# Output stage of the attention phase on GpSimd: residual sum moved to its own pair of buffers, and the wait for the output store moved with the final add

A Trainium2 kernel in raw Bass, reviewed for correctness before it was run.

## The reference

~~~python
import numpy as np
import jax
import jax.numpy as jnp
def _softmax(x, axis=-1):
    return jax.nn.softmax(x, axis=axis)
def _gelu(x):
    return jax.nn.gelu(x, approximate=True)
def _silu(x):
    return jax.nn.silu(x)
def _sigmoid(x):
    return jax.nn.sigmoid(x)
def _layernorm(x, axis=-1, eps=1e-05):
    m = jnp.mean(x, axis=axis, keepdims=True)
    v = jnp.var(x, axis=axis, keepdims=True)
    return (x - m) / jnp.sqrt(v + eps)
def _scatter_add(tgt, idx, src, axis=0):
    return tgt.at[idx].add(src)
def _segment_sum(src, seg, n):
    return jax.ops.segment_sum(src, seg, n)
kernel_name = 'mk_cond_resid_d2_seqx_r4_178309'
def setup_inputs(seed: int=0):
    np.random.seed(seed)
    _w = jnp.asarray
    def _rec_inputs():
        import jax
        import jax.numpy as jnp
        _rk = jax.random.key(seed)
        x = 8.748e-05 + 1 * jax.random.normal(jax.random.fold_in(_rk, 1), (128, 64, 512), jnp.float32)
        _lenS = 64 - jax.random.randint(jax.random.fold_in(_rk, 7), (128,), 0, max(1, 64 // 4) + 1, jnp.int32)
        _lenS2 = 64 - jax.random.randint(jax.random.fold_in(_rk, 8), (128,), 0, max(1, 64 // 4) + 1, jnp.int32)
        cond_2048 = -9.80646e-05 + 1.00041 * jax.random.normal(jax.random.fold_in(_rk, 11), (128, 512), jnp.float32)
        return (x, cond_2048)
    x, cond_2048 = _rec_inputs()
    def _L0_cond_setup():
        import jax, jax.numpy as jnp
        import numpy as np
        DT = 0.01
        EPSILON = 0.08
        ALPHA = 0.7
        BETA = 0.8
        CLAMP = 20.0
        B, T, N = (64, 128, 512)
        def _derivative(q, p, drive, coupling, bias):
            i_couple = jnp.tanh(q) @ coupling.T
            dq = q - q ** 3 / 3.0 - p + drive + i_couple + bias
            dp = EPSILON * (q + ALPHA - BETA * p)
            return (dq, dp)
        def _rk4_step(q, p, drive, coupling, bias):
            dq1, dp1 = _derivative(q, p, drive, coupling, bias)
            dq2, dp2 = _derivative(q + 0.5 * DT * dq1, p + 0.5 * DT * dp1, drive, coupling, bias)
            dq3, dp3 = _derivative(q + 0.5 * DT * dq2, p + 0.5 * DT * dp2, drive, coupling, bias)
            dq4, dp4 = _derivative(q + DT * dq3, p + DT * dp3, drive, coupling, bias)
            q_next = q + DT / 6.0 * (dq1 + 2 * dq2 + 2 * dq3 + dq4)
            p_next = p + DT / 6.0 * (dp1 + 2 * dp2 + 2 * dp3 + dp4)
            q_next = jnp.clip(q_next, -CLAMP, CLAMP)
            p_next = jnp.clip(p_next, -CLAMP, CLAMP)
            return (q_next, p_next)
        key = jax.random.key(seed)
        k1, k2, k3, k4 = jax.random.split(key, 4)
        return {'q0': jax.random.normal(k1, (B, N), dtype=jnp.float32), 'p0': jax.random.normal(k2, (B, N), dtype=jnp.float32), 'input_drive_seq': jax.random.normal(k3, (B, T, N), dtype=jnp.float32), 'coupling': jax.random.normal(k4, (N, N), dtype=jnp.float32) * 0.01, 'bias': jnp.zeros((N,), dtype=jnp.float32)}
    _L0_cond_all = _L0_cond_setup()
    _L0_cond_in = {k: v for k, v in _L0_cond_all.items() if k in ('coupling', 'bias')}
    del _L0_cond_all
    def _L1_cond_setup():
        import jax, jax.numpy as jnp
        import numpy as np
        HEADS = 16
        EPS = 1e-06
        def _rms_norm(x, g):
            xf = x.astype(jnp.float32)
            y = xf * jax.lax.rsqrt(jnp.mean(xf * xf, axis=-1, keepdims=True) + EPS)
            return y.astype(x.dtype) * g
        key = jax.random.key(seed)
        ks = jax.random.split(key, 6)
        b, n, dim, emb_dim = (4, 512, 512, 512)
        d_head = dim // HEADS
        return {'x': jax.random.normal(ks[0], (b, n, dim), jnp.float32), 'emb': jax.random.normal(ks[1], (b, 1, emb_dim), jnp.float32), 'W_emb': jax.random.normal(ks[2], (emb_dim, 2 * dim), jnp.float32) * emb_dim ** (-0.5), 'b_emb': jnp.zeros((2 * dim,), jnp.float32), 'g_norm': jnp.ones((dim,), jnp.float32), 'W_qkv': jax.random.normal(ks[3], (dim, 3 * dim), jnp.float32) * dim ** (-0.5), 'g_q': jnp.ones((d_head,), jnp.float32), 'g_k': jnp.ones((d_head,), jnp.float32), 'W_out': jax.random.normal(ks[4], (dim, dim), jnp.float32) * dim ** (-0.5)}
    _L1_cond_all = _L1_cond_setup()
    _L1_cond_in = {k: v for k, v in _L1_cond_all.items() if k in ('W_emb', 'b_emb', 'g_norm', 'W_qkv', 'g_q', 'g_k', 'W_out')}
    del _L1_cond_all
    return {'x': x, 'cond_2048': cond_2048, 'L0_cond_coupling': _L0_cond_in['coupling'], 'L0_cond_bias': _L0_cond_in['bias'], 'L1_cond_W_emb': _L1_cond_in['W_emb'], 'L1_cond_b_emb': _L1_cond_in['b_emb'], 'L1_cond_g_norm': _L1_cond_in['g_norm'], 'L1_cond_W_qkv': _L1_cond_in['W_qkv'], 'L1_cond_g_q': _L1_cond_in['g_q'], 'L1_cond_g_k': _L1_cond_in['g_k'], 'L1_cond_W_out': _L1_cond_in['W_out']}
def reference(x, cond_2048, L0_cond_coupling, L0_cond_bias, L1_cond_W_emb, L1_cond_b_emb, L1_cond_g_norm, L1_cond_W_qkv, L1_cond_g_q, L1_cond_g_k, L1_cond_W_out):
    import jax
    import jax.numpy as jnp
    def _L0_cond_ref(q0, p0, input_drive_seq, coupling, bias):
        import jax, jax.numpy as jnp
        import numpy as np
        DT = 0.01
        EPSILON = 0.08
        ALPHA = 0.7
        BETA = 0.8
        CLAMP = 20.0
        B, T, N = (64, 128, 512)
        def _derivative(q, p, drive, coupling, bias):
            i_couple = jnp.tanh(q) @ coupling.T
            dq = q - q ** 3 / 3.0 - p + drive + i_couple + bias
            dp = EPSILON * (q + ALPHA - BETA * p)
            return (dq, dp)
        def _rk4_step(q, p, drive, coupling, bias):
            dq1, dp1 = _derivative(q, p, drive, coupling, bias)
            dq2, dp2 = _derivative(q + 0.5 * DT * dq1, p + 0.5 * DT * dp1, drive, coupling, bias)
            dq3, dp3 = _derivative(q + 0.5 * DT * dq2, p + 0.5 * DT * dp2, drive, coupling, bias)
            dq4, dp4 = _derivative(q + DT * dq3, p + DT * dp3, drive, coupling, bias)
            q_next = q + DT / 6.0 * (dq1 + 2 * dq2 + 2 * dq3 + dq4)
            p_next = p + DT / 6.0 * (dp1 + 2 * dp2 + 2 * dp3 + dp4)
            q_next = jnp.clip(q_next, -CLAMP, CLAMP)
            p_next = jnp.clip(p_next, -CLAMP, CLAMP)
            return (q_next, p_next)
        drive_tbn = jnp.swapaxes(input_drive_seq, 0, 1)
        def scan_fn(carry, drive):
            q, p = carry
            q, p = _rk4_step(q, p, drive, coupling, bias)
            return ((q, p), q)
        (_, _), q_trace_tbn = jax.lax.scan(scan_fn, (q0, p0), drive_tbn)
        return jnp.swapaxes(q_trace_tbn, 0, 1)
    def _L1_cond_ref(x, emb, W_emb, b_emb, g_norm, W_qkv, g_q, g_k, W_out):
        import jax, jax.numpy as jnp
        import numpy as np
        HEADS = 16
        EPS = 1e-06
        def _rms_norm(x, g):
            xf = x.astype(jnp.float32)
            y = xf * jax.lax.rsqrt(jnp.mean(xf * xf, axis=-1, keepdims=True) + EPS)
            return y.astype(x.dtype) * g
        b, n, dim = x.shape
        h = HEADS
        d = dim // h
        scale_shift = emb @ W_emb + b_emb
        scale, shift = jnp.split(scale_shift, 2, axis=-1)
        xn = _rms_norm(x, g_norm) * (1.0 + scale) + shift
        qkv = xn @ W_qkv
        qkv = qkv.reshape(b, n, 3, h, d)
        q, k, v = jnp.moveaxis(qkv, 2, 0)
        q = jnp.swapaxes(q, 1, 2)
        k = jnp.swapaxes(k, 1, 2)
        v = jnp.swapaxes(v, 1, 2)
        q = _rms_norm(q, g_q)
        k = _rms_norm(k, g_k)
        logits = jnp.einsum('bhqd,bhkd->bhqk', q, k) * d ** (-0.5)
        attn = jax.nn.softmax(logits, axis=-1)
        o = jnp.einsum('bhqk,bhkd->bhqd', attn, v)
        o = jnp.swapaxes(o, 1, 2).reshape(b, n, dim)
        return o + o @ W_out
    x = x + _L0_cond_ref(cond_2048, cond_2048, x, L0_cond_coupling, L0_cond_bias)
    x = x + _L1_cond_ref(x, cond_2048[:, None, :], L1_cond_W_emb, L1_cond_b_emb, L1_cond_g_norm, L1_cond_W_qkv, L1_cond_g_q, L1_cond_g_k, L1_cond_W_out)
    return x
_drawn_inputs = setup_inputs
def setup_inputs(seed=0):
    import zlib
    import numpy as np
    out = dict(_drawn_inputs(seed))
    spreads = {'L0_cond_bias': (0.0, 0.1),
     'L1_cond_b_emb': (0.0, 0.1),
     'L1_cond_g_norm': (1.0, 0.2),
     'L1_cond_g_q': (1.0, 0.6),
     'L1_cond_g_k': (1.0, 0.6)}
    factors = {}
    for name, (base, spread) in spreads.items():
        noise = np.random.default_rng([zlib.crc32(name.encode()), seed]).standard_normal(out[name].shape)
        drawn = base * np.exp(spread * noise) if base else spread * noise
        out[name] = jnp.asarray(drawn.astype(out[name].dtype))
    for name, factor in factors.items():
        out[name] = (out[name] * factor).astype(out[name].dtype)
    return out
~~~

## The kernel before

This version passed the check below.

Parts that the change does not touch are left out, as marked.

~~~python
from contextlib import ExitStack
import numpy as np
import concourse.bass as bass
from concourse import mybir
F32 = mybir.dt.float32
F32R = mybir.dt.float32r
I32 = mybir.dt.int32
ALU = mybir.AluOpType
ACT = mybir.ActivationFunctionType
AX = mybir.AxisListType
P = 128
DT, EPSILON, ALPHA, BETA, CLAMP = 0.01, 0.08, 0.7, 0.8, 20.0
HEADS, EPS = 16, 1e-6
STAGES = 4
P_SHIFT = ALPHA / BETA
def rk4_weights():
    q1, q2, q3, q4, p, drive = np.eye(6)
    half = 0.5 * DT
    def dp(q, p_stage):
        return EPSILON * (q - BETA * p_stage)
    p2 = p + half * dp(q1, p)
    p3 = p + half * dp(q2, p2)
    p4 = p + DT * dp(q3, p3)
    p_next = p + DT / 6.0 * (dp(q1, p) + 2 * dp(q2, p2) + 2 * dp(q3, p3) + dp(q4, p4))
    base = [
        q1 + half * (drive - p),
        q1 + half * (drive - p2),
        q1 + DT * (drive - p3),
        (q2 + 2 * q3 + q4 - q1) / 3.0 + DT / 6.0 * (drive - p4),
    ]
    step = [half, half, DT, DT / 6.0]
    return step, [[float(v) for v in b] for b in base], [float(v) for v in p_next]
def fhn_attention_kernel(nc, x, cond, coupling, bias, w_emb, b_emb, g_norm, w_qkv, g_q, g_k, w_out, out):
    B, T, N = x.shape
    C = N // P
    D = N // HEADS
    HG = P // D
    G = HEADS // HG
    HP = HEADS // 2
    PAIRS = B * T // P
    assert B == P and 2 * T == P and C * P == N and G == C
    A_STEP, BASE, P_NEXT = rk4_weights()
    Q1, Q2, Q3, Q4, PP, DR = range(6)
    NEWTON_STEPS = 3
    ROOT_OPS = 4 + 3 * NEWTON_STEPS
    COMBOS = 11
    x1_scratch = nc.dram_tensor("x1_scratch", (B, T, N), F32, kind="Internal").ap()
    qk_scratch = nc.dram_tensor("qk_scratch", (B, T, 2 * N), F32, kind="Internal").ap()
    v_scratch = nc.dram_tensor("v_scratch", (B, 2, T, N), F32, kind="Internal").ap()
    with ExitStack() as ctx:
        def sb(name, shape, dt=F32):
            return ctx.enter_context(nc.sbuf_tensor(name, shape, dt))
        def sem(name):
            return ctx.enter_context(nc.semaphore(name))
        psum = ctx.enter_context(nc.psum_tensor("psum", [P, 8, 512], F32))
        ps_couple, ps_qT, ps_cube, ps_tanh, ps_xnT = (psum[:, n, :] for n in range(5))
        ps_qkv = [psum[:, 5 + n, :] for n in range(3)]
        ps_QT, ps_KT, ps_O, ps_Y = psum[:, 0, :], psum[:, 1, :], psum[:, 6, :], psum[:, 7, :]
        ps_S = psum[:, 2:4, :].rearrange("p a n -> p (a n)")
        ps_PT = psum[:, 4:6, :].rearrange("p a n -> p (a n)")
        ident = sb("ident", [P, P])
        bias_row = sb("bias_row", [P, N])
        gs_row = sb("gs_row", [P, N])
        shift_row = sb("shift_row", [P, N])
        emb_bias = sb("emb_bias", [P, 2 * N])
        gq_col = sb("gq_col", [P, 1])
        gk_col = sb("gk_col", [P, 1])
        gqk_col = sb("gqk_col", [P, 1])
        condT = sb("condT", [P, C, P])
        stage_w = sb("stage_w", [P, C, 3 * N])
        wout_f32 = sb("wout_f32", [P, C, N])
        couple_hi = sb("couple_hi", [P, C, N], F32R)
        couple_lo = sb("couple_lo", [P, C, N], F32R)
        wqkv_hi = sb("wqkv_hi", [P, C, 3 * N], F32R)
        wqkv_lo = sb("wqkv_lo", [P, C, 3 * N], F32R)
        wout_hi = sb("wout_hi", [P, C, N], F32R)
        wout_lo = sb("wout_lo", [P, C, N], F32R)
        q = [sb(f"q{s + 1}", [P, N]) for s in range(STAGES)]
        p_state = sb("p_state", [P, N])
        p_sum = sb("p_sum", [P, N])
        qraw = sb("qraw", [P, N])
        b_term = sb("b_term", [P, N])
        tanh_hi = sb("tanh_hi", [P, N], F32R)
        tanh_lo = sb("tanh_lo", [P, N], F32R)
        x_in = [sb(f"x_in{k}", [P, N]) for k in range(2)]
        drive = sb("drive", [P, N])
        drive_s = [sb(f"drive_s{n}", [P, N]) for n in range(3)]
        q1_s = [sb(f"q1_s{s}", [P, N]) for s in range(1, STAGES)]
        base_all = sb("base_all", [P, STAGES * N])
        base = [base_all[:, s * N:(s + 1) * N] for s in range(STAGES)]
        p_s3 = sb("p_s3", [P, N])
        p_s = [base[0], base[1], base[2], p_s3[:, :]]
        x1 = sb("x1", [P, N])
        sq_dump = condT[:, :, :].rearrange("p c n -> p (c n)")
        sumsq = sb("sumsq", [P, 1])
        sumsq_eps = sb("sumsq_eps", [P, 1])
        minus_half = sb("minus_half", [P, 1])
        eps_col = sb("eps_col", [P, 1])
        rms = sb("rms", [P, 1])
        xg = sb("xg", [P, N])
        xn = sb("xn", [P, N])
        xnT_hi = sb("xnT_hi", [P, C, P], F32R)
        xnT_lo = sb("xnT_lo", [P, C, P], F32R)
        head_sum = sb("head_sum", [P, 2 * HEADS])
        head_eps = sb("head_eps", [P, 2 * HEADS])
        head_half = sb("head_half", [P, 2 * HEADS])
        head_rms = sb("head_rms", [P, 2 * HEADS])
        head_tmp = sb("head_tmp", [P, 2 * HEADS])
        qk_row = sb("qk_row", [P, 2 * N])
        v_row = sb("v_row", [P, 2, N])
        staged = stage_w[:, :, :].rearrange("p c n -> p (c n)")
        staged_out = wout_f32[:, :, :].rearrange("p c n -> p (c n)")
        qk_in = [staged[:, 2 * k * N:2 * (k + 1) * N] for k in range(2)]
        v_in = [staged[:, (4 + 2 * k) * N:(6 + 2 * k) * N].rearrange("p (b n) -> p b n", b=2) for k in range(2)]
        qk_sq = v_row[:, :, :].rearrange("p e n -> p (e n)")
        qk_norm = qk_row
        KT_diag = staged[:, 8 * N:12 * N].rearrange("p (g b h k) -> p g b h k", g=G, b=2, h=HG)
        PT = base_all[:, 0:2 * N].rearrange("p (h n) -> p h n", h=HP)
        shifted = base_all[:, 2 * N:4 * N].rearrange("p (h k) -> p h k", h=HEADS)
        probs = staged_out[:, 0:2 * N].rearrange("p (h k) -> p h k", h=HEADS)
        y_row = [staged_out[:, (2 + k) * N:(3 + k) * N] for k in range(2)]
        x1_in = [sb(f"x1_in{k}", [P, N]) for k in range(2)]
        QT = sb("QT", [P, G, P])
        neg_max = sb("neg_max", [P, HEADS])
        row_sum = sb("row_sum", [P, HEADS])
        row_rcp = sb("row_rcp", [P, HEADS])
        o_row, y_copy, oT_hi, oT_lo = xn, xg, xnT_hi, xnT_lo
        cond_in, couple_in, wqkv_in, wout_in, wemb_in, rows_in, gcols_in = (
            sem(n) for n in ("cond_in", "couple_in", "wqkv_in", "wout_in", "wemb_in", "rows_in", "gcols_in"))
        ident_zero, ident_ready, zeros_ready = sem("ident_zero"), sem("ident_ready"), sem("zeros_ready")
        coupT_ready, coup_hi_ready, coup_split = sem("coupT_ready"), sem("coup_hi_ready"), sem("coup_split")
        condT_done, condT_copied = sem("condT_done"), sem("condT_copied")
        emb_done, emb_read, emb_step = sem("emb_done"), sem("emb_read"), sem("emb_step")
        wqkv_hi_ready, wqkv_split = sem("wqkv_hi_ready"), sem("wqkv_split")
        wout_hi_ready, wout_split = sem("wout_hi_ready"), sem("wout_split")
        bias_ready, gqk_ready, gqk_step = sem("bias_ready"), sem("gqk_ready"), sem("gqk_step")
        q_ready, qT_ready, tanh_hi_ready, tanh_ready, tanh_lo_ready, coupled = (
            sem(n) for n in ("q_ready", "qT_ready", "tanh_hi_ready", "tanh_ready", "tanh_lo_ready", "coupled"))
        sq_ready, cube_ready, b_ready, combos = sem("sq_ready"), sem("cube_ready"), sem("b_ready"), sem("combos")
        drive_ready, drive_s_ready, p_s_ready, q1_s_ready = (
            sem(n) for n in ("drive_ready", "drive_s_ready", "p_s_ready", "q1_s_ready"))
        pd_ready, base_ready, qk_copied = sem("pd_ready"), sem("base_ready"), sem("qk_copied")
        x_loaded = [sem(f"x_loaded{k}") for k in range(2)]
        x1_ready, x1_stored, sumsq_ready, rms_ready, xg_ready, xn_ready, xnT_ready = (
            sem(n) for n in ("x1_ready", "x1_stored", "sumsq_ready", "rms_ready", "xg_ready", "xn_ready", "xnT_ready"))
        xnT_hi_ready, xnT_lo_ready, qkv_done = sem("xnT_hi_ready"), sem("xnT_lo_ready"), sem("qkv_done")
        half_ready, sumsq_eps_ready = sem("half_ready"), sem("sumsq_eps_ready")
        v_ready, qk_stored, v_stored = sem("v_ready"), sem("qk_stored"), sem("v_stored")
        qk_loaded, v_loaded, x1_loaded, y_stored = (
            [sem(f"{n}{k}") for k in range(2)] for n in ("qk_loaded", "v_loaded", "x1_loaded", "y_stored"))
        QKT_ready, QT_copied, KT_copied, S_ready, max_ready, shifted_ready, probs_ready = (
            sem(n) for n in ("QKT_ready", "QT_copied", "KT_copied", "S_ready", "max_ready", "shifted_ready", "probs_ready"))
        qk_sq_ready, qk_sum_ready, qk_root, qkn_ready = (
            sem(n) for n in ("qk_sq_ready", "qk_sum_ready", "qk_root", "qkn_ready"))
        sum_ready, rcp_ready, PT_ready, PT_copied, O_ready, o_ready, oT_ready = (
            sem(n) for n in ("sum_ready", "rcp_ready", "PT_ready", "PT_copied", "O_ready", "o_ready", "oT_ready"))
        oT_hi_ready, oT_lo_ready, Y_ready, Y_copied, resid_ready, y_ready = (
            sem(n) for n in ("oT_hi_ready", "oT_lo_ready", "Y_ready", "Y_copied", "resid_ready", "y_ready"))
        coupling_nat = stage_w[:, :, 0:N]
        wemb_nat = stage_w[:, :, N:3 * N]
        wqkv_nat = stage_w[:, :, :]
        def rows(t):
            return bass.ds(t, 1)
        block = ctx.enter_context(nc.Block())
        @block.sync
        def _(sp):
            sp.dma_start(coupling_nat, coupling.rearrange("(c n) m -> n c m", c=C)).then_inc(couple_in, 16)
            sp.dma_start(q[1][:, :], cond).then_inc(cond_in, 16)
            sp.dma_start(x_in[0][:, :], x[:, 0, :]).then_inc(x_loaded[0], 16)
            sp.dma_start(x_in[1][:, :], x[:, 1, :]).then_inc(x_loaded[1], 16)
            sp.dma_start(bias_row[:, :], bias.partition_broadcast(P)).then_inc(rows_in, 16)
            sp.dma_start(gs_row[:, :], g_norm.partition_broadcast(P)).then_inc(rows_in, 16)
            sp.dma_start(emb_bias[:, :], b_emb.partition_broadcast(P)).then_inc(rows_in, 16)
            sp.dma_start(wemb_nat, w_emb.rearrange("(c p) n -> p c n", c=C)).then_inc(wemb_in, 16)
            sp.dma_start(wout_f32[:, :, :], w_out.rearrange("(c p) n -> p c n", c=C)).then_inc(wout_in, 16)
            for h in range(HG):
                sp.dma_start(gq_col[h * D:(h + 1) * D, :], g_q.unsqueeze(1)).then_inc(gcols_in, 16)
                sp.dma_start(gk_col[h * D:(h + 1) * D, :], g_k.unsqueeze(1)).then_inc(gcols_in, 16)
            sp.wait_ge(coupT_ready, C)
            sp.wait_ge(emb_done, 2)
            sp.dma_start(wqkv_nat, w_qkv.rearrange("(c p) n -> p c n", c=C)).then_inc(wqkv_in, 16)
            def load_x(t, k):
                sp.wait_ge(x1_ready, t - 1)
                sp.dma_start(x_in[k][:, :], x[:, rows(t), :].rearrange("b o n -> b (o n)")).then_inc(x_loaded[k], 16)
            def store_x1(t):
                sp.wait_ge(x1_ready, t + 1)
                sp.dma_start(x1_scratch[:, rows(t), :].rearrange("b o n -> b (o n)"), x1[:, :]).then_inc(x1_stored, 16)
            def store_qk(t):
                sp.wait_ge(qk_copied, t + 1)
                sp.dma_start(qk_scratch[:, rows(t), :].rearrange("b o n -> b (o n)"), qk_row[:, :]).then_inc(qk_stored, 16)
            def store_v(t):
                sp.wait_ge(v_ready, t + 1)
                sp.dma_start(v_scratch[:, :, rows(t), :].rearrange("b e o n -> b e (o n)"), v_row[:, :, :]).then_inc(v_stored, 16)
            def step(t, k, ahead=True):
                if ahead:
                    load_x(t + 1, 1 - k)
                store_x1(t - 1)
                store_qk(t - 2)
                store_v(t - 2)
            load_x(2, 0)
            store_x1(0)
            with sp.Fori(1, T // 2 - 1) as m:
                for k in range(2):
                    step(m * 2 + k, k)
            step(T - 2, 0)
            step(T - 1, 1, ahead=False)
            store_x1(T - 1)
            for t in (T - 2, T - 1):
                store_qk(t)
                store_v(t)
            x1_tok = x1_scratch.rearrange("(i b) t n -> i (b t) n", b=2)
            qk_tok = qk_scratch.rearrange("(i b) t n -> i (b t) n", b=2)
            v_tok = v_scratch.rearrange("(i b) e t n -> i (e t) b n", b=2)
            y_tok = out.rearrange("(i b) t n -> i (b t) n", b=2)
            def tile_of(a, i):
                return a[bass.ds(i, 1)]
            def load_qk(i, k):
                sp.dma_start(qk_in[k], tile_of(qk_tok, i).rearrange("o p n -> (o p) n")).then_inc(qk_loaded[k], 16)
            def load_vx(i, k):
                sp.dma_start(v_in[k], tile_of(v_tok, i).rearrange("o p b n -> (o p) b n")).then_inc(v_loaded[k], 16)
                sp.dma_start(x1_in[k][:, :], tile_of(x1_tok, i).rearrange("o p n -> (o p) n")).then_inc(x1_loaded[k], 16)
            def store_y(i, k):
                sp.wait_ge(y_ready, i + 1)
                sp.dma_start(tile_of(y_tok, i).rearrange("o p n -> (o p) n"), y_row[k]).then_inc(y_stored[k], 16)
            def refill_qk(i, k):
                sp.wait_ge(qkn_ready, i - 1)
                load_qk(i, k)
            sp.wait_ge(qk_stored, 16 * T)
            load_qk(0, 0)
            load_qk(1, 1)
            sp.wait_ge(v_stored, 16 * T)
            sp.wait_ge(x1_stored, 16 * T)
            load_vx(0, 0)
            refill_qk(2, 0)
            refill_qk(3, 1)
            def steady(i, k, qk=True, first=False, store=True):
                if qk:
                    refill_qk(i + 4, k)
                if not first:
                    sp.wait_ge(O_ready, i)
                    sp.wait_ge(resid_ready, i)
                load_vx(i + 1, 1 - k)
                if store:
                    store_y(i - 2, k)
            steady(0, 0, first=True, store=False)
            steady(1, 1, store=False)
            with sp.Fori(1, PAIRS // 2 - 2) as m:
                for k in range(2):
                    steady(m * 2 + k, k)
            for i in range(PAIRS - 4, PAIRS - 1):
                steady(i, i % 2, qk=False)
            for i in range(PAIRS - 3, PAIRS):
                store_y(i, i % 2)
            for k in range(2):
                sp.wait_ge(y_stored[k], 16 * (PAIRS // 2))
        @block.tensor
        def _(pe):
# ... lines 258 to 274 left out
            PRODUCTS = [(a, w, c) for a, w in ((xnT_hi, wqkv_hi), (xnT_hi, wqkv_lo), (xnT_lo, wqkv_hi)) for c in range(C)]
# ... lines 276 to 313 left out
            BEFORE, AFTER = (5, 5, 5, 5), (5, 2, 5, 4)
            FIRST = (BEFORE[2] + AFTER[2] + BEFORE[3] + AFTER[3], 36 - BEFORE[1] - AFTER[1], 0, BEFORE[2] + AFTER[2])
# ... lines 316 to 336 left out
            step(1, True, False, True)
            with pe.Fori(1, T // 2 - 1) as m:
                for k in range(2):
                    step(m * 2 + k, True, True, True)
# ... lines 341 to 379 left out
            def transpose_o(i):
                pe.wait_ge(o_ready, i + 1)
                for c in range(C):
                    mm = pe.transpose(ps_O[:, c * P:(c + 1) * P], o_row[:, c * P:(c + 1) * P], ident[:, :])
                mm.then_inc(oT_ready, 1)
            def project_out(i, fresh=False):
                if not fresh:
                    pe.wait_ge(Y_copied, i)
                for j, (a, w) in enumerate(((oT_hi, wout_hi), (oT_hi, wout_lo), (oT_lo, wout_hi))):
                    if j == 0:
# ... lines 390 to 394 left out
                mm.then_inc(Y_ready, 1)
            def pair(i, k, m, first=False, fresh=False, score=True, qk=True):
                if score:
                    scores(i + 1)
# ... lines 399 to 401 left out
                if not first:
                    project_out(i - 1, fresh)
                transpose_o(i)
                if score:
# ... lines 406 to 412 left out
            pe.wait_ge(wout_split, 1)
            pair(0, 0, 0, first=True)
            pair(1, 1, 0, fresh=True)
            with pe.Fori(1, PAIRS // 2 - 1) as m:
                for k in range(2):
                    pair(m * 2 + k, k, m)
            pair(PAIRS - 2, 0, PAIRS // 2 - 1, qk=False)
            pair(PAIRS - 1, 1, PAIRS // 2 - 1, score=False, qk=False)
            project_out(PAIRS - 1)
        @block.scalar
        def _(act):
# ... lines 424 to 517 left out
            step(3, False, True, True)
            with act.Fori(2, T // 2 - 1) as m:
                for k in range(2):
                    step(m * 2 + k, False, True, True)
# ... lines 522 to 556 left out
            def copy_Y(i, first=False):
                act.wait_ge(Y_ready, i + 1)
                if not first:
                    act.wait_ge(y_ready, i)
                act.activation(y_copy[:, :], ps_Y, ACT.Copy).then_inc(Y_copied, 1)
            def pair(i, k, m, score=True, qk=True, square=True, first=False, fresh=False):
                if score:
                    exp(i + 1)
# ... lines 565 to 572 left out
                if not first:
                    copy_Y(i - 1, fresh)
            square_qk(0, 0, 0, first=True)
            square_qk(1, 1, 0)
# ... lines 577 to 585 left out
            square_qk(3, 1, 1)
            pair(0, 0, 0, first=True)
            pair(1, 1, 0, fresh=True)
            with act.Fori(1, PAIRS // 2 - 2) as m:
                for k in range(2):
                    pair(m * 2 + k, k, m)
            for i in range(PAIRS - 4, PAIRS - 2):
                pair(i, i % 2, i // 2, square=False)
            pair(PAIRS - 2, 0, 0, qk=False, square=False)
            pair(PAIRS - 1, 1, 0, score=False, qk=False, square=False)
            copy_Y(PAIRS - 1)
        @block.vector
        def _(dve):
            stt = dve.scalar_tensor_tensor
            def cube(n, src):
                dve.wait_ge(sq_ready, n + 1)
                stt(ps_cube, ps_cube, -3.0, src, ALU.add, ALU.mult).then_inc(cube_ready, 1)
            def tanh_split(n):
                dve.wait_ge(tanh_ready, n + 1)
                dve.tensor_tensor(tanh_lo[:, :], ps_tanh, tanh_hi[:, :].bitcast(F32), ALU.subtract).then_inc(tanh_lo_ready, 1)
            def b_of(n, s):
                dve.wait_ge(cube_ready, n + 1)
                stt(b_term[:, :], ps_cube, -A_STEP[s] / 3.0, base[s][:, :], ALU.mult, ALU.add).then_inc(b_ready, 1)
            def combine(dst, src, w, add):
                return stt(dst[:, :], src[:, :], w, add[:, :], ALU.mult, ALU.add)
            def next_q(n, s, dst, done):
                dve.wait_ge(b_ready, n + 1)
                dve.wait_ge(coupled, n + 1)
                stt(dst[:, :], ps_couple, A_STEP[s], b_term[:, :], ALU.mult, ALU.add).then_inc(done, 1)
            def norm_x(t):
                dve.wait_ge(rms_ready, t + 1)
# ... lines 617 to 623 left out
            dve.tensor_copy(q[0][:, :], q[1][:, :]).then_inc(q_ready, 1)
            dve.tensor_scalar(p_state[:, :], q[1][:, :], -P_SHIFT, None, ALU.add).then_inc(combos, 1)
            dve.wait_ge(rows_in, 48)
            dve.tensor_scalar(bias_row[:, :], bias_row[:, :], -P_SHIFT, None, ALU.add).then_inc(bias_ready, 1)
            for c in range(C):
                dve.wait_ge(coup_hi_ready, c + 1)
                dve.tensor_tensor(couple_lo[:, c, :], psum[:, c, :], couple_hi[:, c, :].bitcast(F32), ALU.subtract).then_inc(coup_split, 1)
            dve.wait_ge(emb_done, 2)
            dve.tensor_tensor(shift_row[:, :], psum[:, 6, :], emb_bias[:, N:2 * N], ALU.add).then_inc(emb_read, 1)
            dve.tensor_tensor(emb_bias[:, 0:N], psum[:, 5, :], emb_bias[:, 0:N], ALU.add).then_inc(emb_read, 1)
            dve.wait_ge(emb_read, 2)
            stt(gs_row[:, :], emb_bias[:, 0:N], 1.0, gs_row[:, :], ALU.add, ALU.mult).then_inc(emb_step, 1)
            dve.wait_ge(emb_step, 1)
            dve.tensor_scalar(gs_row[:, :], gs_row[:, :], float(np.sqrt(N)), None, ALU.mult).then_inc(emb_step, 1)
# ... lines 638 to 706 left out
            dve.tensor_tensor(wout_lo[:, :, :], wout_f32[:, :, :], wout_hi[:, :, :].bitcast(F32), ALU.subtract).then_inc(wout_split, 1)
            with dve.Fori(1, T // 2) as m:
                for k in range(2):
                    step(m * 2 + k, True)
            norm_x(T - 1)
            split_xnT(T - 1)
            def sum_qk(i):
                dve.wait_ge(qk_sq_ready, i + 1)
                dve.tensor_reduce(head_sum[:, :], qk_sq.rearrange("p (h d) -> p h d", d=D), AX.X, ALU.add).then_inc(qk_sum_ready, 1)
            def head_root(i, lo=0, hi=ROOT_OPS):
                r0 = ROOT_OPS * i
                for j in range(lo, hi):
                    if j == 0:
                        dve.wait_ge(qk_sum_ready, i + 1)
                        o = dve.tensor_scalar(head_eps[:, :], head_sum[:, :], D * EPS, None, ALU.add)
                    elif j == 1:
                        o = dve.tensor_scalar(head_half[:, :], head_sum[:, :], D * EPS, -0.5, ALU.add, ALU.mult)
                    elif j == 2:
                        dve.wait_ge(qk_root, r0 + 1)
                        o = dve.tensor_scalar(head_tmp[:, :].bitcast(I32), head_eps[:, :].bitcast(I32), 1, None,
                                              ALU.logical_shift_right)
                    elif j == 3:
# ... lines 729 to 731 left out
                        o = dve.tensor_scalar(head_rms[:, :].bitcast(I32), head_tmp[:, :].bitcast(I32), -1.0,
                                              float(0x5F3759DF), ALU.mult, ALU.add)
                    else:
                        dve.wait_ge(qk_root, r0 + j)
# ... lines 736 to 739 left out
                        else:
                            o = stt(head_rms[:, :], head_tmp[:, :], 1.5, head_rms[:, :], ALU.add, ALU.mult)
                    o.then_inc(qk_root, 1)
            S = ps_S.rearrange("p (h k) -> p h k", k=T)
# ... lines 744 to 748 left out
            def shift(i, half):
                h = halves[half]
                dve.wait_ge(max_ready, 2 * i + half + 1)
                dve.tensor_tensor(shifted[:, h, :], S[:, h, :], neg_max[:, h].unsqueeze(2).to_broadcast([P, HP, T]),
                                  ALU.add).then_inc(shifted_ready, 1)
            def sum_probs(i):
                dve.wait_ge(probs_ready, 2 * i + 2)
                dve.tensor_reduce(row_sum[:, :], probs[:, :, :], AX.X, ALU.add).then_inc(sum_ready, 1)
            def invert_sum(i):
                dve.wait_ge(sum_ready, i + 1)
                dve.reciprocal(row_rcp[:, :], row_sum[:, :]).then_inc(rcp_ready, 1)
            def norm_o(i, first=False):
                dve.wait_ge(rcp_ready, i + 1)
                dve.wait_ge(O_ready, i + 1)
                if not first:
                    dve.wait_ge(resid_ready, i)
                dve.tensor_tensor(o_row[:, :].rearrange("p (h d) -> p h d", d=D), ps_O.rearrange("p (h d) -> p h d", d=D),
                                  row_rcp[:, :].unsqueeze(2).to_broadcast([P, HEADS, D]), ALU.mult).then_inc(o_ready, 1)
            def split_oT(i):
                dve.wait_ge(oT_hi_ready, i + 1)
                flat = "p c n -> p (c n)"
                dve.tensor_tensor(oT_lo[:, :, :].rearrange(flat), ps_O, oT_hi[:, :, :].bitcast(F32).rearrange(flat),
                                  ALU.subtract).then_inc(oT_lo_ready, 1)
            def pair(i, score=True, root=True, total=True, first=False):
                def small(lo, hi):
                    if root:
                        head_root(i + 3, lo, hi)
                if score:
                    row_max(i + 1, 0)
                    small(0, 2)
                    row_max(i + 1, 1)
                    small(2, 3)
                    shift(i + 1, 0)
                    small(3, 4)
                    shift(i + 1, 1)
                    small(4, 5)
                norm_o(i, first)
                small(5, 6)
                if score:
                    sum_probs(i + 1)
                    small(6, 7)
                    invert_sum(i + 1)
                small(7, ROOT_OPS)
                split_oT(i)
                if total:
                    sum_qk(i + 4)
            sum_qk(0)
            head_root(0)
            sum_qk(1)
            head_root(1)
            for half in range(2):
                row_max(0, half)
                shift(0, half)
            sum_qk(2)
            head_root(2)
            sum_probs(0)
            invert_sum(0)
            sum_qk(3)
            pair(0, first=True)
            with dve.Fori(1, PAIRS - 4) as i:
                pair(i)
            pair(PAIRS - 4, total=False)
            pair(PAIRS - 3, root=False, total=False)
            pair(PAIRS - 2, root=False, total=False)
            pair(PAIRS - 1, score=False, root=False, total=False)
        @block.gpsimd
        def _(pool):
            def add(dst, a, b):
                return pool.tensor_tensor(dst[:, :], a[:, :], b[:, :], ALU.add)
            def add_p(t, s, first=False):
                if s == 0:
                    pool.wait_ge(drive_s_ready, t + 1)
                if s == 3 and not first:
                    pool.wait_ge(b_ready, 4 * t)
                pool.wait_ge(p_s_ready, 4 * t + s + 1)
                pool.tensor_tensor(base[s], drive_s[(0, 0, 1, 2)[s]][:, :], p_s[s], ALU.add).then_inc(pd_ready, 1)
            def add_q1(t, s):
                if s == 0:
                    pool.wait_ge(q_ready, 4 * t + 1)
                    src = q[0]
                else:
                    pool.wait_ge(q1_s_ready, 3 * t + s)
                    src = q1_s[s - 1]
                pool.wait_ge(pd_ready, 4 * t + s + 1)
                add(base[s], base[s], src).then_inc(base_ready, 1)
            def make_drive(t, k, m, first=False):
                pool.wait_ge(x_loaded[k], 16 * m + 16)
                if not first:
                    pool.wait_ge(drive_s_ready, t)
                add(drive, x_in[k], bias_row).then_inc(drive_ready, 1)
            def make_x1(t, k, first=False):
                pool.wait_ge(q_ready, 4 * t + 5)
                if not first:
                    pool.wait_ge(x1_stored, 16 * t)
                add(x1, x_in[k], q[0]).then_inc(x1_ready, 1)
            def rms_x(t, first=False):
                pool.wait_ge(sumsq_ready, t + 1)
                if first:
                    pool.wait_ge(half_ready, 2)
                pool.tensor_tensor(sumsq_eps[:, :], sumsq[:, :], eps_col[:, :], ALU.add).then_inc(sumsq_eps_ready, 1)
                pool.wait_ge(sumsq_eps_ready, t + 1)
                pool.tensor_tensor(rms[:, :], sumsq_eps[:, :], minus_half[:, :], ALU.pow).then_inc(rms_ready, 1)
            def shift_x(t, first=False):
                pool.wait_ge(xg_ready, t + 1)
                if not first:
                    pool.wait_ge(xnT_ready, t)
                add(xn, xg, shift_row).then_inc(xn_ready, 1)
            pool.memset(ident[:, :], 0.0).then_inc(ident_zero, 1)
            pool.wait_ge(ident_zero, 1)
            pool.affine_select(out=ident[:, :], in_=ident[:, :], compare_op=ALU.not_equal, fill=1.0,
                               base=0, pattern=[[-1, P]], channel_multiplier=1).then_inc(ident_ready, 1)
            pool.memset(minus_half[:, :], -0.5).then_inc(half_ready, 1)
            pool.memset(eps_col[:, :], N * EPS).then_inc(half_ready, 1)
            pool.wait_ge(bias_ready, 1)
            make_drive(0, 0, 0, first=True)
            add_p(0, 0)
            add_p(0, 1)
            pool.memset(v_row[:, :, :], 0.0).then_inc(zeros_ready, 1)
            def step(t, k, m, last, fill_one, x_first=False):
                add_q1(t, 0)
                if fill_one:
                    make_x1(t - 1, 1 - k, x_first)
                add_q1(t, 1)
                if fill_one:
                    rms_x(t - 1, x_first)
                add_p(t, 2)
                add_q1(t, 2)
                if fill_one:
                    if x_first:
                        pool.wait_ge(emb_read, 2)
                    shift_x(t - 1, x_first)
                add_p(t, 3, first=not fill_one)
                add_q1(t, 3)
                if not last:
                    make_drive(t + 1, 1 - k, m + k)
                    add_p(t + 1, 0)
                    add_p(t + 1, 1)
            step(0, 0, 0, False, False)
            step(1, 1, 0, False, True, x_first=True)
            pool.wait_ge(wqkv_split, 1)
            pool.memset(KT_diag[:, :, :, :, :], 0.0).then_inc(zeros_ready, 1)
            with pool.Fori(1, T // 2 - 1) as m:
                for k in range(2):
                    step(m * 2 + k, k, m, False, True)
            step(T - 2, 0, T // 2 - 1, False, True)
            step(T - 1, 1, T // 2 - 1, True, True)
            make_x1(T - 1, 1)
            rms_x(T - 1)
            shift_x(T - 1)
            def residual(i, k, m, fresh=False):
                pool.wait_ge(o_ready, i + 1)
                pool.wait_ge(x1_loaded[k], 16 * m + 16)
                if not fresh:
                    pool.wait_ge(y_stored[k], 16 * m)
                pool.tensor_tensor(y_row[k], o_row[:, :], x1_in[k][:, :], ALU.add).then_inc(resid_ready, 1)
            def add_y(i, k):
                pool.wait_ge(resid_ready, i + 1)
                pool.wait_ge(Y_copied, i + 1)
                pool.tensor_tensor(y_row[k], y_row[k], y_copy[:, :], ALU.add).then_inc(y_ready, 1)
            def norm_qk(i, k, first=False):
                pool.wait_ge(qk_root, ROOT_OPS * (i + 1))
                if not first:
                    pool.wait_ge(QKT_ready, i)
                pool.tensor_tensor(qk_norm[:, :].rearrange("p (h d) -> p h d", d=D), qk_in[k].rearrange("p (h d) -> p h d", d=D),
                                   head_rms[:, :].unsqueeze(2).to_broadcast([P, 2 * HEADS, D]), ALU.mult).then_inc(qkn_ready, 1)
            norm_qk(0, 0, first=True)
            norm_qk(1, 1)
            norm_qk(2, 0)
            residual(0, 0, 0, fresh=True)
            norm_qk(3, 1)
            residual(1, 1, 0, fresh=True)
            norm_qk(4, 0)
            add_y(0, 0)
            with pool.Fori(1, PAIRS // 2 - 2) as m:
                for k in range(2):
                    residual(m * 2 + k, k, m)
                    norm_qk(m * 2 + k + 3, 1 - k)
                    add_y(m * 2 + k - 1, 1 - k)
            residual(PAIRS - 4, 0, PAIRS // 2 - 2)
            norm_qk(PAIRS - 1, 1)
            add_y(PAIRS - 5, 1)
            for i in range(PAIRS - 3, PAIRS):
                residual(i, i % 2, i // 2)
                add_y(i - 1, (i - 1) % 2)
            add_y(PAIRS - 1, 1)
_INS = ["x", "cond_2048", "L0_cond_coupling", "L0_cond_bias", "L1_cond_W_emb", "L1_cond_b_emb", "L1_cond_g_norm",
        "L1_cond_W_qkv", "L1_cond_g_q", "L1_cond_g_k", "L1_cond_W_out"]
def kernel(**inputs):
    import numpy as _np
    import concourse.bacc as _bacc
    from concourse import mybir as _mybir
    from concourse.bass_utils import run_bass_kernel_spmd as _run
    nc = _bacc.Bacc("TRN2", target_bir_lowering=False, num_devices=1)
    arrays, args = {}, []
    for name in _INS:
        a = _np.ascontiguousarray(inputs[name])
        arrays[f"in_{name}"] = a
        args.append(nc.dram_tensor(f"in_{name}", a.shape, _mybir.dt.from_np(a.dtype), kind="ExternalInput").ap())
    shape = inputs["x"].shape
    args.append(nc.dram_tensor("out_0", shape, _mybir.dt.float32, kind="ExternalOutput").ap())
    fhn_attention_kernel(nc, *args)
    r = _run(nc, [arrays], core_ids=[0])
    return r.results[0]["out_0"]
~~~

## The change

The sum of attention output and first-layer output no longer goes into the output row buffer. It goes into two idle tiles from the recurrence, `q[0:2]`, and `add_y` combines it with the projected output into `y_row[k]`. `residual` then need not wait for the store of two pairs earlier, so `resid_ready`, which releases `norm_o` and the next loads, can fire sooner. The GpSimd schedule is also folded into one `pair` helper, with more pairs peeled in front of the loop.

~~~diff
--- before.py
+++ after.py
@@ -123,8 +123,9 @@
         QT = sb("QT", [P, G, P])
         neg_max = sb("neg_max", [P, HEADS])
         row_sum = sb("row_sum", [P, HEADS])
         row_rcp = sb("row_rcp", [P, HEADS])
+        resid = q[0:2]
         o_row, y_copy, oT_hi, oT_lo = xn, xg, xnT_hi, xnT_lo
         cond_in, couple_in, wqkv_in, wout_in, wemb_in, rows_in, gcols_in = (
             sem(n) for n in ("cond_in", "couple_in", "wqkv_in", "wout_in", "wemb_in", "rows_in", "gcols_in"))
         ident_zero, ident_ready, zeros_ready = sem("ident_zero"), sem("ident_ready"), sem("zeros_ready")
@@ -894,18 +895,18 @@
             step(T - 1, 1, T // 2 - 1, True, True)
             make_x1(T - 1, 1)
             rms_x(T - 1)
             shift_x(T - 1)
-            def residual(i, k, m, fresh=False):
+            def residual(i, k, m):
                 pool.wait_ge(o_ready, i + 1)
                 pool.wait_ge(x1_loaded[k], 16 * m + 16)
+                add(resid[k], o_row, x1_in[k]).then_inc(resid_ready, 1)
+            def add_y(i, k, m, fresh=False):
+                pool.wait_ge(resid_ready, i + 1)
+                pool.wait_ge(Y_copied, i + 1)
                 if not fresh:
                     pool.wait_ge(y_stored[k], 16 * m)
-                pool.tensor_tensor(y_row[k], o_row[:, :], x1_in[k][:, :], ALU.add).then_inc(resid_ready, 1)
-            def add_y(i, k):
-                pool.wait_ge(resid_ready, i + 1)
-                pool.wait_ge(Y_copied, i + 1)
-                pool.tensor_tensor(y_row[k], y_row[k], y_copy[:, :], ALU.add).then_inc(y_ready, 1)
+                pool.tensor_tensor(y_row[k], resid[k][:, :], y_copy[:, :], ALU.add).then_inc(y_ready, 1)
             def norm_qk(i, k, first=False):
                 pool.wait_ge(qk_root, ROOT_OPS * (i + 1))
                 if not first:
                     pool.wait_ge(QKT_ready, i)
@@ -913,25 +914,25 @@
                                    head_rms[:, :].unsqueeze(2).to_broadcast([P, 2 * HEADS, D]), ALU.mult).then_inc(qkn_ready, 1)
             norm_qk(0, 0, first=True)
             norm_qk(1, 1)
             norm_qk(2, 0)
-            residual(0, 0, 0, fresh=True)
+            def pair(i, k, m, fresh=False):
+                residual(i, k, m)
+                norm_qk(i + 3, 1 - k)
+                add_y(i - 1, 1 - k, m - 1 + k, fresh)
+            residual(0, 0, 0)
             norm_qk(3, 1)
-            residual(1, 1, 0, fresh=True)
-            norm_qk(4, 0)
-            add_y(0, 0)
-            with pool.Fori(1, PAIRS // 2 - 2) as m:
+            pair(1, 1, 0, fresh=True)
+            pair(2, 0, 1, fresh=True)
+            pair(3, 1, 1)
+            with pool.Fori(2, PAIRS // 2 - 2) as m:
                 for k in range(2):
-                    residual(m * 2 + k, k, m)
-                    norm_qk(m * 2 + k + 3, 1 - k)
-                    add_y(m * 2 + k - 1, 1 - k)
-            residual(PAIRS - 4, 0, PAIRS // 2 - 2)
-            norm_qk(PAIRS - 1, 1)
-            add_y(PAIRS - 5, 1)
+                    pair(m * 2 + k, k, m)
+            pair(PAIRS - 4, 0, PAIRS // 2 - 2)
             for i in range(PAIRS - 3, PAIRS):
                 residual(i, i % 2, i // 2)
-                add_y(i - 1, (i - 1) % 2)
-            add_y(PAIRS - 1, 1)
+                add_y(i - 1, (i - 1) % 2, (i - 1) // 2)
+            add_y(PAIRS - 1, 1, PAIRS // 2 - 1)
 _INS = ["x", "cond_2048", "L0_cond_coupling", "L0_cond_bias", "L1_cond_W_emb", "L1_cond_b_emb", "L1_cond_g_norm",
         "L1_cond_W_qkv", "L1_cond_g_q", "L1_cond_g_k", "L1_cond_W_out"]
 def kernel(**inputs):
     import numpy as _np
~~~

## The check

The check is the build for the chip, then a run in the instruction-level simulator with its race detector on. The run must end, and the outputs must be finite and agree with the reference within bounds. The ways it can end:

A. it passes
B. a data race: two accesses to the same memory (SBUF, PSUM or DRAM) that nothing orders, a PSUM bank conflict among them
C. a semaphore race: a wait that different increments can meet, or an increment or clear that is not ordered with a wait and can change what the wait sees
D. deadlock or hang: instructions wait on each other for ever, whether the build finds the cycle, the simulator stops, or the run times out
E. NaN or inf turns up in an output or on the way
F. wrong values: finite, but they differ from the reference by more than the check allows
G. a read of memory that was never written or still holds another tile's data, or an access out of bounds
H. the build refuses the kernel: no space, an operand or instruction that the hardware rules do not allow, or a check of the builder such as low-precision accumulation
I. the chip stops the program with an error

## The review, before the run

**Schedule.** `PAIRS` is 64. The old GpSimd order was residual(i), norm_qk(i+3), add_y(i-1), with the first pairs peeled. The new order is the same sequence. `pair(1)`, `pair(2)` and `pair(3)` are peeled, `Fori(2, 30)` covers pairs 4 to 59, then comes `pair(60)` and a tail of 61 to 63. `norm_qk` runs for 0 to 63 once each, and `residual` and `add_y` run 64 times each. Buffer parity holds: pair i has k = i % 2, so `norm_qk(i + 3, 1 - k)` and `add_y(i - 1, 1 - k, ...)` pick the right halves.

**y_stored counts.** `add_y(j)` must wait for j // 2 earlier stores on its half.
- `pair` passes `m - 1 + k` with j = 2m + k - 1. For k = 0, j = 2(m-1)+1 gives m-1. For k = 1, j = 2m gives m.
- `pair(3,1,1)` waits for 16 on `y_stored[0]` before `add_y(2)`. `pair(4)` waits for 16 on `y_stored[1]` before `add_y(3)`.
- `pair(60,0,30)` gives 29 for j = 59. The tail gives 30, 30, 31, and the last call 31.
- The two `fresh` calls are `add_y(0)` and `add_y(1)`, which have no earlier store.

**Semaphore mixing.** `store_y(i)` waits for `y_ready` i+1. That increment follows the `y_stored[k]` wait inside `add_y(i)`. Two stores of one half are never in flight together, so partial DMA counts cannot satisfy a wait. `x1_loaded` is unchanged: `load_vx` still waits on `resid_ready`, and `residual` still waits for `16 * m + 16`.

**Deadlock.** The store wait only moves later in an identical GpSimd order. `store_y(i-2)` in `steady(i)` needs `qkn_ready` i+3, `O_ready` i, `resid_ready` i and `y_ready` i-1. All four come before `add_y(i)`, which follows residual(i+1) and norm_qk(i+4). No cycle appears.

**Reuse of q[0] and q[1].** The last use of `q[0]` is `make_x1(T - 1)`. Its `x1_ready` lets SP store `x1`. SP then waits `x1_stored, 16 * T` before `load_vx(0, 0)`, and `residual(0)` waits on `x1_loaded[0]`. Reads by PE, ScalarE and VectorE feed `coupled`, `sq_ready` and later VectorE work ahead of `norm_o`, and `residual` waits on `o_ready`. No phase-two alias shown uses these tiles.

**y_row.** It aliases `wout_f32`, whose last reader is the weight split. PE waits `wout_split` before its first pair, and `Y_copied` orders `add_y(0)` behind that. `probs` uses the other two quarters.

**Least trusted place: resid[k] across two pairs.**
- Read after write is covered by `pool.wait_ge(resid_ready, i + 1)` in `add_y`. Write after write is covered because `add_y(i-2)` already saw `residual(i-2)` complete.
- Write after read is different. `residual(i)` overwrites the tile that `add_y(i-2)` reads, and the two are adjacent on GpSimd.
- The old `y_stored` wait proved that read finished; the new `residual` has only `o_ready` and `x1_loaded`. The visible chains reach back only to older adds: `copy_Y(i-2)` waits for `y_ready` i-2, which is `add_y(i-3)`. The load for pair i follows `store_y(i-4)`.
- Only GpSimd program order therefore separates the two.
- The Trainium skill page "GPSIMD Engine Reference" says each core serves its own 16 partitions and starts the next instruction after finishing its share of the last. Both operands have the same partitions and layout, so the overwrite cannot overtake the read on the same core. The documented hazard is reading what a different core wrote, which does not occur here.
- A detector that demands a completion wait even for a same-engine overwrite after a read would report this pair.

**Other.** Shapes are all [128, 512] fp32 in SBUF, and `add` slices tensors correctly. The order (o + x1) + y is unchanged, so the numerics are unchanged. Every `resid` read follows a write. No new SBUF is allocated. Expressions such as `16 * (m - 1 + k)` resemble register arithmetic already used in the loops.

Chances: A 0.68, B 0.24, C 0.02, D 0.02, E 0.005, F 0.01, G 0.01, H 0.01, I 0.005.

Forecast: A

## The result

The version failed with a data race.

~~~text
RaceCondition: Single-core race (core 0)
WRITE(q1) without proper synchronization with prior op READ(q1) which is Pool instruction #851, but this WRITE is only synchronized with Pool instructions through #850.
Prior Instruction I-3233 :  PL TensorTensor wait:S[Y_copied]>=1 out=[dt.float32@wout_f32_set+1024:[[2048, 128], [1, 512]]] in=[dt.float32@q1_set:[[512, 128], [1, 512]], dt.float32@xg_set:[[512, 128], [1, 512]]] op=AluOpType.add  update:S[y_ready]++1
Current Instruction I-3236 :  PL TensorTensor wait:S[x1_loaded0]>=32 out=[dt.float32@q1_set:[[512, 128], [1, 512]]] in=[dt.float32@xn_set:[[512, 128], [1, 512]], dt.float32@x1_in0_set:[[512, 128], [1, 512]]] op=AluOpType.add  update:S[resid_ready]++1
~~~

## The repair

A later version passed the same check. Against the failing version:

~~~diff
--- before.py
+++ after.py
@@ -890,42 +890,44 @@
             pool.memset(KT_diag[:, :, :, :, :], 0.0).then_inc(zeros_ready, 1)
             with pool.Fori(1, T // 2 - 1) as m:
                 for k in range(2):
                     step(m * 2 + k, k, m, False, True)
             step(T - 2, 0, T // 2 - 1, False, True)
             step(T - 1, 1, T // 2 - 1, True, True)
             make_x1(T - 1, 1)
             rms_x(T - 1)
             shift_x(T - 1)
-            def residual(i, k, m):
+            def residual(i, k, m, fresh=False):
                 pool.wait_ge(o_ready, i + 1)
+                if not fresh:
+                    pool.wait_ge(y_ready, i - 1)
                 pool.wait_ge(x1_loaded[k], 16 * m + 16)
                 add(resid[k], o_row, x1_in[k]).then_inc(resid_ready, 1)
             def add_y(i, k, m, fresh=False):
                 pool.wait_ge(resid_ready, i + 1)
                 pool.wait_ge(Y_copied, i + 1)
                 if not fresh:
                     pool.wait_ge(y_stored[k], 16 * m)
                 pool.tensor_tensor(y_row[k], resid[k][:, :], y_copy[:, :], ALU.add).then_inc(y_ready, 1)
             def norm_qk(i, k, first=False):
                 pool.wait_ge(qk_root, ROOT_OPS * (i + 1))
                 if not first:
                     pool.wait_ge(QKT_ready, i)
                 pool.tensor_tensor(qk_norm[:, :].rearrange("p (h d) -> p h d", d=D), qk_in[k].rearrange("p (h d) -> p h d", d=D),
                                    head_rms[:, :].unsqueeze(2).to_broadcast([P, 2 * HEADS, D]), ALU.mult).then_inc(qkn_ready, 1)
             norm_qk(0, 0, first=True)
             norm_qk(1, 1)
             norm_qk(2, 0)
             def pair(i, k, m, fresh=False):
-                residual(i, k, m)
+                residual(i, k, m, fresh=isinstance(i, int) and i == 1)
                 norm_qk(i + 3, 1 - k)
                 add_y(i - 1, 1 - k, m - 1 + k, fresh)
-            residual(0, 0, 0)
+            residual(0, 0, 0, fresh=True)
             norm_qk(3, 1)
             pair(1, 1, 0, fresh=True)
             pair(2, 0, 1, fresh=True)
             pair(3, 1, 1)
             with pool.Fori(2, PAIRS // 2 - 2) as m:
                 for k in range(2):
                     pair(m * 2 + k, k, m)
             pair(PAIRS - 4, 0, PAIRS // 2 - 2)
             for i in range(PAIRS - 3, PAIRS):
~~~

## Which parts matter

Each of these was run through the same check:

- only the part of the repair at lines 899 to 901 (from `def residual(i, k, m):`) of the failing version: was refused by the build ("ValueError: I-3221: sem-ge-imm wait on semaphore #190 (y_ready) compares with -1, which the hardware reads as unsigned 4294967295. A wait value must be between 0 and 2147483647. /   line 953, in kernel: r = _run(nc, [arrays], core_ids=[0])")

## Why

The fault is a write after read on the GpSimd queue, over the new buffers `resid = q[0:2]`.

**Which instructions.**
- The later instruction waits for `x1_loaded0` >= 32. In `residual`, `16 * m + 16` equals 32 with m = 1, and buffer 0 means k = 0. That is `residual(2, 0, 1)`, called from `pair(2, 0, 1, fresh=True)`. Its output `q1` is the tile `q[0]`, so it is `resid[0]`.
- The earlier instruction waits for `Y_copied` >= 1, so it is `add_y(0)`, the last call of `pair(1, 1, 0, fresh=True)`. It reads `q1` and `xg` (`y_copy`) and writes `wout_f32` at offset 1024, which is `y_row[0]`.

**What order there was.** `residual(2)` waits for `o_ready` >= 3 and `x1_loaded[0]` >= 32. Neither implies that `add_y(0)` has completed.
- The load behind `x1_loaded[0]` is `load_vx(2, 0)`, issued in `steady(1, 1, store=False)`. The first store, `store_y(0, 0)`, comes only in the next step, so the load carries no `y_ready`.
- The VectorE and SP lines shown lead from `o_ready` and `x1_loaded[0]` back to earlier `residual` and `norm_qk` work.

The detector therefore found the write synchronized through #850, one short of #851, the read. In the code shown, `norm_qk(4)` comes just before `add_y(0)`. The chain that reaches #850 probably passes through the `head_rms` update in `head_root(5)`, but its wait lines are left out, so this is an inference.

Before the change, the `residual` of pair 2 waited for `y_stored[0]` >= 16. That store runs after `y_ready` >= 1, so the wait also proved `add_y(0)` complete. The change moved the wait into `add_y`, which protects `y_row`. Nothing replaced it for the new buffer. Program order on GpSimd remained, and the detector does not accept it.

**The repair.** The curing line is `pool.wait_ge(y_ready, i - 1)`. `y_ready` is raised once by each `add_y`, in order, so a value of i - 1 means `add_y(0)` to `add_y(i - 2)` have finished. `add_y(i - 2)` is the last reader of `resid[i % 2]`. For `residual(2)` the wait is for 1, exactly the missing edge. Later pairs and `resid[1]` get the same edge. It is a true completion wait, so it creates the order instead of hiding its absence. It cannot block for ever, because GpSimd has already issued that `add_y` when it reaches the wait. It does not bring the store wait back into `residual`.

The `fresh` arguments do not bear on the race. The run with only the `residual` part was refused because the value was -1, which is `residual(0)`. So `residual(0, 0, 0, fresh=True)` is needed for the build. The flag for i == 1 skips a wait for 0, which lies in the range the build message allows; leaving that flag out was not run.

**Not settled.** The tool reported one pair of instructions. That `residual(3)` against `add_y(1)`, and every later pair, would be reported likewise is expected from the lines shown, but parts of the code are left out and it was not run.

## On a chip

Probably only the checker objects. The Trainium skill, "GPSIMD Engine Reference", says each Q7 core handles its own 16 partitions and starts the next instruction after finishing its share of the last; both adds use the same partitions at the same offsets, so a core would overwrite `resid[0]` only after its own read. That page does not treat a write after a read explicitly, and no chip run is shown.

## The review in hindsight

The review found the exact place, `residual(i)` overwriting what `add_y(i-2)` reads, and saw that the old `y_stored` wait had ordered the two. It named the cause and still chose A, with B at 0.24.

The wrong step is letting this sentence decide the forecast: "Both operands have the same partitions and layout, so the overwrite cannot overtake the read on the same core." That argues about the silicon, while the check is a race detector. The forecast assumed, unchecked, that the detector credits program order within GpSimd, although the review named the other case.

The code gave evidence against that. `rms_x` puts `pool.wait_ge(sumsq_eps_ready, t + 1)` between two adjacent GpSimd instructions on the same partitions. `add_q1` waits for `pd_ready`, which GpSimd itself raises. `add_y` waits for `resid_ready`, also its own. By the review's argument all three would be needless. They guard reads after writes, so they do not prove the rule for overwrites, but they show a kernel that nowhere in these places relies on queue order.

"Only GpSimd program order therefore separates the two" was the finding, and it should have carried the forecast. The other closed points (store counts, `norm_qk` coverage, deadlock, `y_row`) agree with the repaired version passing.

## What to carry to other kernels

When a wait moves from one instruction to another, list every ordering it gave, indirect ones included: a wait on a store also proved that the add feeding the store was done. When an intermediate moves to a new buffer, find its last reader and the semaphore that proves this read complete before the next overwrite, even when both run on one engine. The detector in this check asked for such a completion wait between two adjacent GpSimd instructions. When a wait value is an index less a constant, work out the first indices: -1 is refused by the build.
